# A change to a kernel

A Trainium2 kernel in raw Bass for eight cores. Each change is traced through the code before it is run; then its result is given, and at the end why.

## The inputs

From the reference program:

~~~python
kernel_name = 'mk_seq_preln_d1_jaxref_1024_80472a'
def setup_inputs(seed: int = 0):
    np.random.seed(seed)
    _w = jnp.asarray
    def _L0_attn_setup():
        import jax, jax.numpy as jnp
        import numpy as np
        B, S, D, H, DH, FF = (4, 4096, 1024, 16, 64, 4096)
        EPS = 1e-06
        def _layer_norm(x, g, b):
            m = jnp.mean(x, axis=-1, keepdims=True)
            v = jnp.mean(jnp.square(x - m), axis=-1, keepdims=True)
            return (x - m) * jax.lax.rsqrt(v + 1e-05) * g + b
        key = jax.random.key(seed)
        ks = jax.random.split(key, 8)
        s = 0.02
        return {'src': jax.random.normal(ks[0], (B, S, D), dtype=jnp.float32), 'Wq': jax.random.normal(ks[1], (D, H * DH), dtype=jnp.float32) * s, 'bq': jnp.zeros((H * DH,), jnp.float32), 'Wk': jax.random.normal(ks[2], (D, H * DH), dtype=jnp.float32) * s, 'bk': jnp.zeros((H * DH,), jnp.float32), 'Wv': jax.random.normal(ks[3], (D, H * DH), dtype=jnp.float32) * s, 'bv': jnp.zeros((H * DH,), jnp.float32), 'Wo': jax.random.normal(ks[4], (H * DH, D), dtype=jnp.float32) * s, 'bo': jnp.zeros((D,), jnp.float32), 'W1': jax.random.normal(ks[5], (D, FF), dtype=jnp.float32) * s, 'b1': jnp.zeros((FF,), jnp.float32), 'W2': jax.random.normal(ks[6], (FF, D), dtype=jnp.float32) * s, 'b2': jnp.zeros((D,), jnp.float32), 'g1': jnp.ones((D,), jnp.float32), 'be1': jnp.zeros((D,), jnp.float32), 'g2': jnp.ones((D,), jnp.float32), 'be2': jnp.zeros((D,), jnp.float32)}
    _L0_attn_in = _L0_attn_setup()
    def _L0_ffn_setup():
        import jax, jax.numpy as jnp
        import numpy as np
        R = 64
        key = jax.random.key(seed)
        k1, k2, k3 = jax.random.split(key, 3)
        B, S, D_IN, D_OUT = (8, 4096, 1024, 1024)
        x = jax.random.normal(k1, (B, S, D_IN), dtype=jnp.float32)
        weight = jax.random.normal(k2, (D_OUT, D_IN), dtype=jnp.float32) * (1.0 / np.sqrt(D_IN))
        disha = jax.random.normal(k3, (R, D_OUT), dtype=jnp.float32) * 0.01
        return {'x': x, 'weight': weight, 'disha': disha}
    _L0_ffn_in = _L0_ffn_setup()
    _d = {
        "L0_attn_src": _L0_attn_in["src"],
        "L0_attn_Wq": _L0_attn_in["Wq"],
        "L0_attn_bq": _L0_attn_in["bq"],
        "L0_attn_Wk": _L0_attn_in["Wk"],
        "L0_attn_bk": _L0_attn_in["bk"],
        "L0_attn_Wv": _L0_attn_in["Wv"],
        "L0_attn_bv": _L0_attn_in["bv"],
        "L0_attn_Wo": _L0_attn_in["Wo"],
        "L0_attn_bo": _L0_attn_in["bo"],
        "L0_attn_W1": _L0_attn_in["W1"],
        "L0_attn_b1": _L0_attn_in["b1"],
        "L0_attn_W2": _L0_attn_in["W2"],
        "L0_attn_b2": _L0_attn_in["b2"],
        "L0_attn_g1": _L0_attn_in["g1"],
        "L0_attn_be1": _L0_attn_in["be1"],
        "L0_attn_g2": _L0_attn_in["g2"],
        "L0_attn_be2": _L0_attn_in["be2"],
        "L0_ffn_weight": _L0_ffn_in["weight"],
        "L0_ffn_disha": _L0_ffn_in["disha"],
    }
    _x0 = _d["L0_attn_src"]
    _d["L0_attn_src"] = jax.random.normal(jax.random.fold_in(jax.random.key(seed), 1), (8, 4096, 1024), dtype=_x0.dtype)
    del _x0
    return _d
~~~

## The kernel

This version passes the check below. Parts that the changes do not touch are left out, as marked.

~~~python
import contextlib
import numpy as np
import ml_dtypes
import concourse.bass as bass
import concourse.mybir as mybir
from concourse.bass_utils import run_bass_kernel_spmd
F32 = mybir.dt.float32
BF16 = mybir.dt.bfloat16
U8 = mybir.dt.uint8
AF = mybir.ActivationFunctionType
ALU = mybir.AluOpType
S, D, P, T, H, DH, FF = 4096, 1024, 128, 32, 16, 64, 4096
NCH = D // P
NFCH = FF // P
NSUP = T // 2
LAG = 5
HALF = 512
EPS_LN = 1e-5
EPS_Z = 1e-6
BF = np.dtype(ml_dtypes.bfloat16)
def build_nc():
    nc = bass.Bass("TRN2", target_bir_lowering=False, dynamic_dma_scratch_size=2048)
    x_d = nc.dram_tensor("x", [S, D], F32, kind="ExternalInput").ap()
    wq_d = nc.dram_tensor("Wq", [D, D], F32, kind="ExternalInput").ap()
    wk_d = nc.dram_tensor("Wk", [D, D], F32, kind="ExternalInput").ap()
    wv_d = nc.dram_tensor("Wv", [D, D], F32, kind="ExternalInput").ap()
    wo_d = nc.dram_tensor("Wo", [D, D], F32, kind="ExternalInput").ap()
    w1_d = nc.dram_tensor("W1", [D, FF], F32, kind="ExternalInput").ap()
    w2_d = nc.dram_tensor("W2", [FF, D], F32, kind="ExternalInput").ap()
    wf_d = nc.dram_tensor("WfT", [D, D], F32, kind="ExternalInput").ap()
    dsh_d = nc.dram_tensor("disha2", [P, D], F32, kind="ExternalInput").ap()
    bqb_d = nc.dram_tensor("bqr", [P, D], F32, kind="ExternalInput").ap()
    bvc_d = nc.dram_tensor("bvc", [P, NCH], F32, kind="ExternalInput").ap()
    b1_d = nc.dram_tensor("b1c", [P, NFCH], F32, kind="ExternalInput").ap()
    bkb_d = nc.dram_tensor("bkr", [P, D], F32, kind="ExternalInput").ap()
    bob_d = nc.dram_tensor("bor", [P, D], F32, kind="ExternalInput").ap()
    b2b_d = nc.dram_tensor("b2r", [P, D], F32, kind="ExternalInput").ap()
    g1_d = nc.dram_tensor("g1r", [P, D], F32, kind="ExternalInput").ap()
    be1_d = nc.dram_tensor("be1r", [P, D], F32, kind="ExternalInput").ap()
    g2_d = nc.dram_tensor("g2r", [P, D], F32, kind="ExternalInput").ap()
    be2_d = nc.dram_tensor("be2r", [P, D], F32, kind="ExternalInput").ap()
    idb_d = nc.dram_tensor("identb", [P, P], BF16, kind="ExternalInput").ap()
    one_d = nc.dram_tensor("onesb", [P, P], BF16, kind="ExternalInput").ap()
    shr_d = nc.dram_tensor("shareb", [P, P], BF16, kind="ExternalInput").ap()
    out_d = nc.dram_tensor("out", [S, D], F32, kind="ExternalOutput").ap()
    q_d = nc.dram_tensor("q_s", [T, P, D], BF16, kind="Internal").ap()
    xb_d = nc.dram_tensor("xb_s", [T, P, D], F32, kind="Internal").ap()
    ARENA = 227072
    es = contextlib.ExitStack()
    with es:
        arena = es.enter_context(nc.sbuf_tensor("arena", [P, ARENA], U8))
        av = arena.ap()
        def VF(off, n):
            return av[:, off:off + 4 * n].bitcast(F32)
        def VB(off, n):
            return av[:, off:off + 2 * n].bitcast(BF16)
        def chunks(v):
            return v.rearrange("p (c s) -> p c s", c=NCH)
        w2_v = [VB(2048 * c, D) for c in range(NFCH)]
        REG = [65536 + 16384 * r for r in range(6)]
        w1_v = [chunks(VB(REG[j], NCH * D)) for j in range(4)]
        m_v = chunks(VB(REG[4], NCH * D))
        wf_v = chunks(VB(REG[5], NCH * D))
        wk_v = chunks(VB(REG[1], NCH * D))
        wv_v = chunks(VB(REG[4], NCH * D))
        wq_v = chunks(VB(REG[5], NCH * D))
        wo_v = chunks(VB(REG[2], NCH * D))
        W = 163840
# ... lines 69 to 129 left out
        psY = es.enter_context(nc.psum_tensor("psY", [P, 2048], F32))
        psH = es.enter_context(nc.psum_tensor("psH", [P, 1024], F32))
        psS = es.enter_context(nc.psum_tensor("psS", [P, 1024], F32))
        psK, psV = psY[:, 0:1024], psY[:, 1024:2048]
        ybank = [psY[:, 512 * k:512 * (k + 1)] for k in range(4)]
        hbank = [psH[:, 0:256], psH[:, 512:768]]
        sbank = [psS[:, 0:512], psS[:, 512:1024]]
        sbf = [psS.ap().bitcast(BF16)[:, 1024 * k:1024 * (k + 1)] for k in range(2)]
        hbf = [psH.ap().bitcast(BF16)[:, 1024 * k:1024 * (k + 1)] for k in range(2)]
        psT = sbf[1]
        def sema(name):
            return es.enter_context(nc.semaphore(name))
        s_id, s_const, s_rows = sema("id_in"), sema("const_in"), sema("rows_in")
        s_wk = [sema("wk_in%d" % w) for w in range(NCH)]
        s_wv = [sema("wv_in%d" % w) for w in range(NCH)]
        s_wq, s_wo = sema("wq_in"), sema("wo_in")
        s_w2, s_w2b, s_w1 = sema("w2_in"), sema("w2_in_last"), [sema("w1_in%d" % j) for j in range(4)]
        s_x = [sema("x_in%d" % k) for k in range(8)]
        s_x01, s_xeo, s_be2 = [sema("x0_out"), sema("x1_out")], sema("xe_out"), sema("be2_in")
        s_xbst = sema("xb_out")
        s_qst, s_qn = [sema("q_out0"), sema("q_out1")], [sema("q_in0"), sema("q_in1")]
        s_qt = [sema("qT0"), sema("qT1")]
        s_bq, s_g1, s_g2, s_bo, s_b2 = (sema("bq_in"), sema("g1_in"), sema("g2_in"),
                                        sema("bo_in"), sema("b2_in"))
        s_xs, s_xb = [sema("xs_in0"), sema("xs_in1")], sema("xb_in")
        s_wf, s_dsh = [sema("wf_in%d" % k) for k in range(3)], sema("dsh_in")
        s_out = [sema("out0"), sema("out1")]
        s_tr = [sema("srcT0"), sema("srcT1")]
        s_tx, s_tn = [sema("x1T0"), sema("x1T1")], [sema("nT0"), sema("nT1")]
        a_mem, a_bn, a_var, a_ln, a_rstd = (sema("a_mem"), sema("a_bn"), sema("a_var"),
                                            sema("a_ln"), sema("a_rstd"))
        a_src, a_tr, a_ev, a_k, a_v, a_z = (sema("a_src"), sema("a_tr"), sema("a_ev"),
                                            sema("a_k"), sema("a_v"), sema("a_z"))
        a_ke, a_kb, a_vb, a_kv, a_ks, a_xb = (sema("a_ke"), sema("a_kb"), sema("a_vb"),
                                              sema("a_kv"), sema("a_ks"), sema("a_xb"))
        a_q, a_qz, a_qe, a_qt = sema("a_q"), sema("a_qz"), sema("a_qe"), sema("a_qt")
        a_bq, a_bs, a_nmu, a_nma = sema("a_bq"), sema("a_bs"), sema("a_nmu"), sema("a_nma")
        f_hi, f_lo, f_kr, f_kc, f_kv, f_kvz = (
            sema("f_hi"), sema("f_lo"), sema("f_kr"), sema("f_kc"), sema("f_kv"), sema("f_kvz"))
        f_nm, f_m, f_me, f_md, f_pr, f_mem = (
            sema("f_nm"), sema("f_m"), sema("f_me"), sema("f_md"), sema("f_pr"), sema("f_mem"))
        b_h, b_g, b_y, b_yd = sema("b_h"), sema("b_g"), sema("b_y"), sema("b_yd")
        b_src, b_bo, b_at, b_t, b_bnt, b_mvt, b_rt = (sema("b_src"), sema("b_bo"), sema("b_at"),
                                                      sema("b_t"), sema("b_bnt"), sema("b_mvt"),
                                                      sema("b_rt"))
        b_gt, b_x1, b_x1b, b_b2, b_tx, b_xT = (sema("b_gt"), sema("b_x1"), sema("b_x1b"),
                                               sema("b_b2"), sema("b_tx"), sema("b_xT"))
        b_pr, b_den, b_de, b_rc, b_qh = (sema("b_pr"), sema("b_den"), sema("b_de"), sema("b_rc"),
                                         sema("b_qh"))
        b_qtr, b_qT = sema("b_qtr"), sema("b_qT")
        b_u, b_bnu, b_mvu, b_ru, b_gu, b_xa = (sema("b_u"), sema("b_bnu"), sema("b_mvu"),
                                               sema("b_ru"), sema("b_gu"), sema("b_xa"))
        b_bnx, b_mvx, b_rx, b_n, b_tn, b_nT, b_wf, b_o = (
            sema("b_bnx"), sema("b_mvx"), sema("b_rx"), sema("b_n"), sema("b_tn"), sema("b_nT"),
            sema("b_wf"), sema("b_o"))
        e_cen, e_tn, e_nT, s_oe = sema("e_cen"), sema("e_tn"), sema("e_nT"), sema("oe_out")
        b_ws, b_et, b_eu, b_ex = sema("b_ws"), sema("b_et"), sema("b_eu"), sema("b_ex")
        def home(j, sub):
            return slot[2 * (j % 3) + sub]
        def side(j):
            if j == NSUP - 1:
                return slot[2 * ((j + 1) % 3) + 1]
            return slot[2 * ((j + 2) % 3) + 1]
        def q_raw(j, sub):
            if j < 2:
                return slot[5].bitcast(BF16)[:, sub * D:(sub + 1) * D]
            return qf[1] if sub == 0 else home(j, 1).bitcast(BF16)[:, 0:D]
        def k_bank(t):
            return [psK, psV, psH.ap(), psK][t] if t < 4 else psK
        def v_bank(t):
            return [psV, psH.ap(), psK, psV, psK][t] if t < 5 else psV
        def eq(t):
            return eqj if t >= T - LAG else eqs
        def q_bank(t):
            return psV if t in (T - 4, T - 3, T - 1) else psS.ap()
        def q_val(t):
            return zfq if t < T - LAG else q_bank(t)
        def x_buf(t):
            return xe[t - 2] if 2 <= t < 8 else xbuf[t % 2]
        def x_sem(t):
            return s_x[t if t < 8 else t % 2]
        def x_done(eng, t):
            eng.wait_ge(x_sem(t), 16 if t < 8 else 16 * (t // 2 - 2))
        def k_buf(t):
            return kx[t - 2] if 2 <= t < 6 else kbf[t % 2]
        def z_buf(t):
            return zf1 if t in (1, 3, 5) else zf
        def e_buf(t):
            return ebf1 if t in (1, 3, 5) else ebf
        def k_free(eng, t, done):
            if t >= 8:
                eng.wait_ge(done, t - 1)
            elif t >= 6:
                eng.wait_ge(done, t - 5)
        def sync_a(sy):
            def x_load(t):
                if t >= 10:
                    sy.wait_ge(a_xb, t - 1)
                    sy.wait_ge(a_src, t - 1)
                elif t >= 8:
                    sy.wait_ge(s_x01[t - 8], 16)
                sy.dma_start(x_buf(t)[:, :], x_d[t * P:(t + 1) * P, :]).then_inc(x_sem(t), 16)
            def x_keep(t):
                sy.wait_ge(a_xb, t + 1)
                if t >= 8:
                    sy.dma_start(xb_d[t], xbst[:, :]).then_inc(s_xbst, 16)
                else:
                    sy.dma_start(xb_d[t], x_buf(t)[:, :]
                                 ).then_inc(s_x01[t] if t < 2 else s_xeo, 16)
            def src_turn(t):
                g, lo = t // 4, (t % 4) * P
                sy.wait_ge(a_src, t + 1)
                if t >= 8:
                    sy.wait_ge(a_q, t - 7)
                sy.dma_start_transpose(srcT[g % 2][:, :, lo:lo + P], srcbf[t % 2][:, :]
                                       ).then_inc(s_tr[t % 2], 16)
            x_load(0)
            sy.dma_start(identb[:, :], idb_d).then_inc(s_id, 16)
            x_load(1)
            x_load(2)
            sy.wait_ge(s_wk[4], 16)
            x_load(3)
            sy.dma_start(bk1b[:, :], bkb_d).then_inc(s_const, 16)
            x_load(4)
            x_load(5)
            sy.wait_ge(s_wv[5], 16)
            x_load(6)
            sy.dma_start(be2b[:, :], be2_d).then_inc(s_be2, 16)
            x_load(7)
            sy.dma_start(bq1b[:, :], bqb_d).then_inc(s_bq, 16)
            for dst, src in [(onesb, one_d), (b1c, b1_d), (bvc, bvc_d), (shareb, shr_d)]:
                sy.dma_start(dst[:, :], src).then_inc(s_rows, 16)
            x_keep(0)
            x_keep(1)
            src_turn(6)
            x_load(8)
            x_load(9)
            src_turn(7)
            for t in range(2, 6):
                x_keep(t)
            src_turn(8)
            x_keep(6)
            x_keep(7)
            for t in range(8, T):
                if t >= 9:
                    src_turn(t)
                x_keep(t)
                if t < T - 2:
                    x_load(t + 2)
        def pool_a(gp):
            def k_sum(t):
                gp.wait_ge(a_kb, t + 1)
                if t == 0:
                    gp.tensor_copy(kacc[:, :], kbf[0][:, :]).then_inc(a_ks, 1)
                else:
                    gp.wait_ge(a_ks, t)
                    gp.tensor_tensor(kacc[:, :], kacc[:, :], k_buf(t)[:, :],
                                     ALU.add).then_inc(a_ks, 1)
            def w2_load(c):
                gp.dma_start(w2_v[c][:, :], w2_d[c * P:(c + 1) * P, :]).then_inc(s_w2, 16)
            def w_load(t):
                if t == 20:
                    gp.wait_ge(s_xeo, 96)
                    gp.wait_ge(a_bs, 5)
                if t < 28:
                    w2_load(t - 6)
                if 8 <= t < 16:
                    w = t - 8
                    gp.dma_start(wo_v[:, w, :], wo_d[w * P:(w + 1) * P, :]).then_inc(s_wo, 16)
                elif 16 <= t < 24:
                    w = t - 16
                    gp.dma_start(w1_v[0][:, w, :],
                                 w1_d[w * P:(w + 1) * P, 0:D]).then_inc(s_w1[0], 16)
                elif 24 <= t < 29:
                    w2_load(t - 2)
            gp.wait_ge(s_x[0], 16)
            for w in range(NCH):
                gp.dma_start(wk_v[:, w, :], wk_d[w * P:(w + 1) * P, :]).then_inc(s_wk[w], 16)
            for w in range(NCH):
                gp.dma_start(wv_v[:, w, :], wv_d[w * P:(w + 1) * P, :]).then_inc(s_wv[w], 16)
            for w in range(NCH):
                gp.dma_start(wq_v[:, w, :], wq_d[w * P:(w + 1) * P, :]).then_inc(s_wq, 16)
            gp.wait_ge(a_kb, 4)
            for t in range(4):
                k_sum(t)
            for t in range(4, T - 2):
                k_sum(t)
                if t >= 6:
                    w_load(t)
            w2_load(27)
            w2_load(28)
        def q_exp(sc, t):
            if t < T - LAG:
                sc.wait_ge(a_qz, t + 1)
            else:
                sc.wait_ge(a_q, t + 1)
            if t >= 1:
                sc.wait_ge(a_qt, t)
            if t == T - LAG:
                sc.wait_ge(f_kr, 1)
            sc.activation(eq(t)[:, :], q_val(t), AF.Exp, bias=-1.0).then_inc(a_qe, 1)
        def q_store(eng, t):
            eng.wait_ge(a_qt, t + 1)
            eng.dma_start(q_d[t], qn[t % 2][:, :]).then_inc(s_qst[t % 2], 16)
        def act_a(sc):
            def rstd(t):
                sc.wait_ge(a_var, t + 1)
                sc.activation(r0c[:, t:t + 1], r0c[:, t:t + 1], AF.Ln, bias=EPS_LN).then_inc(a_ln, 1)
                sc.wait_ge(a_ln, t + 1)
                sc.activation(r0c[:, t:t + 1], r0c[:, t:t + 1], AF.Exp,
                              scale=-0.5).then_inc(a_rstd, 1)
            def k_exp(t):
                sc.wait_ge(a_z, t + 1)
                if t >= 6:
                    sc.wait_ge(a_kb, t)
                elif t >= 2:
                    sc.wait_ge(a_kb, t - 1)
                sc.activation(e_buf(t)[:, :], z_buf(t)[:, :], AF.Exp, bias=-1.0).then_inc(a_ke, 1)
            def v_out(t):
                sc.wait_ge(a_v, t + 1)
                if t >= 2:
                    sc.wait_ge(a_kv, t - 1)
                sc.activation(vbf[t % 2][:, :], v_bank(t), AF.Copy).then_inc(a_vb, 1)
            def evac(t):
                g, lo = t // 4, (t % 4) * P
                sc.wait_ge(a_tr, t + 1)
                sc.activation(srcT[g % 2][:, :, lo:lo + P], chunks(psT), AF.Copy).then_inc(a_ev, 1)
            def src_scaled(t):
                sc.wait_ge(a_nmu, t - 7)
                sc.wait_ge(a_rstd, t + 1)
                sc.activation(nma[t % 2][:, :], nmu[t % 2][:, :], AF.Identity,
                              scale=r0c[:, t:t + 1]).then_inc(a_nma, 1)
                sc.wait_ge(a_nma, t - 7)
                sc.wait_ge(s_tr[t % 2], 16 * (t // 2 - 3))
                sc.activation(srcbf[t % 2][:, :], x_buf(t)[:, :], AF.Identity,
                              bias=nma[t % 2][:, :], scale=r0c[:, t:t + 1]).then_inc(a_src, 1)
            sc.wait_ge(a_mem, 2)
            sc.activation(rx[0][:, :], ec[:, :], AF.Exp)
            for t in range(4):
                rstd(t)
                evac(t)
            for t in range(3):
                k_exp(t)
            rstd(4)
            k_exp(3)
            evac(4)
            rstd(5)
            k_exp(4)
            evac(5)
            k_exp(5)
            v_out(0)
            v_out(1)
            rstd(6)
            v_out(2)
            rstd(7)
            v_out(3)
            v_out(4)
            q_exp(sc, 0)
            v_out(5)
            rstd(8)
            src_scaled(8)
            q_store(sc, 0)
            for t in range(6, T):
                k_exp(t)
                q_exp(sc, t - LAG)
                if t == T - 1:
                    sc.wait_ge(f_nm, 1)
                    src_norm(sc, 0, 0)
                    src_norm(sc, 0, 1)
                v_out(t)
                if t + 3 < T:
                    rstd(t + 3)
                    src_scaled(t + 3)
                q_store(sc, t - LAG)
        def q_in(v, t):
            v.wait_ge(a_q, t + 1)
            if t == 0:
                v.wait_ge(a_bq, 1)
            else:
                v.wait_ge(a_qt, t)
            v.tensor_tensor(zfq[:, :], psS[:, :], bq1b[:, :], ALU.add).then_inc(a_qz, 1)
        def q_out(v, t):
            v.wait_ge(a_qe, t + 1)
            if t >= 2:
                v.wait_ge(s_qst[t % 2], 16 * (t // 2))
            elif t == 0:
                v.wait_ge(a_kb, 6)
            v.scalar_tensor_tensor(qn[t % 2][:, :], eq(t)[:, :], 1.0, q_val(t), ALU.min,
                                   ALU.max).then_inc(a_qt, 1)
        def bq_split(v, k):
            if k == 0:
                v.wait_ge(a_bq, 1)
                v.wait_ge(a_kv, 4)
                v.wait_ge(a_ks, 4)
                ii = v.tensor_copy(bqs[:, :], bq1b[:, :])
            elif k == 1:
                v.wait_ge(a_bs, 1)
                ii = v.tensor_tensor(bqt[:, :], bq1b[:, :], bqs[:, :], ALU.subtract)
            elif k == 2:
# ... lines 429 to 449 left out
        def dve_a(v):
            def stats(t):
                p = t % 2
                x_done(v, t)
                if t >= 2:
                    v.wait_ge(a_var, t - 1)
                v.bn_stats(bnst[p][:, 0, :], x_buf(t)[:, 0:512])
                v.bn_stats(bnst[p][:, 1, :], x_buf(t)[:, 512:1024]).then_inc(a_bn, 1)
                v.wait_ge(a_bn, t + 1)
                v.bn_aggr(mrc[:, :, t], bnst[p][:, :, :]).then_inc(a_var, 1)
                if t >= 8:
                    v.wait_ge(a_var, t + 1)
                    if t >= 10:
                        v.wait_ge(a_nma, t - 9)
                    v.tensor_scalar(nmu[p][:, :], m0c[:, t:t + 1], -1.0, None,
                                    ALU.mult).then_inc(a_nmu, 1)
            def norm(t):
                if t >= 2:
                    v.wait_ge(a_tr, t - 1)
                v.wait_ge(a_rstd, t + 1)
                v.tensor_scalar(srcbf[t % 2][:, :], x_buf(t)[:, :], m0c[:, t:t + 1],
                                r0c[:, t:t + 1], ALU.subtract, ALU.mult).then_inc(a_src, 1)
            def x_be2(t):
                if t == 0:
                    v.wait_ge(s_be2, 16)
                if t >= 9:
                    v.wait_ge(s_xbst, 16 * (t - 8))
                elif t < 8:
                    v.wait_ge(a_src, t + 1)
                v.tensor_tensor(xbst[:, :] if t >= 8 else x_buf(t)[:, :], x_buf(t)[:, :],
                                be2b[:, :], ALU.add).then_inc(a_xb, 1)
            def k_in(t):
                v.wait_ge(a_k, t + 1)
                if t >= 6:
                    v.wait_ge(a_kb, t)
                elif t >= 2:
                    v.wait_ge(a_kb, t - 1)
                elif t == 0:
                    v.wait_ge(a_mem, 4)
                v.tensor_tensor(z_buf(t)[:, :], k_bank(t), bk1b[:, :], ALU.add).then_inc(a_z, 1)
            def k_out(t):
                v.wait_ge(a_ke, t + 1)
                k_free(v, t, a_kv)
                k_free(v, t, a_ks)
                v.scalar_tensor_tensor(k_buf(t)[:, :], e_buf(t)[:, :], 1.0, z_buf(t)[:, :], ALU.min,
                                       ALU.max).then_inc(a_kb, 1)
            v.memset(ec[:, 0:1], EPS_LN).then_inc(a_mem, 1)
            v.memset(km1[:, 0:1], -1.0).then_inc(a_mem, 1)
            v.memset(mhc[:, 0:1], -0.5).then_inc(a_mem, 1)
            for t in range(4):
                stats(t)
                norm(t)
            v.wait_ge(s_const, 16)
            v.tensor_scalar(bk1b[:, :], bk1b[:, :], 1.0, None, ALU.add).then_inc(a_mem, 1)
            k_in(0)
            k_in(1)
            k_out(0)
            stats(4)
            k_in(2)
            norm(4)
            k_out(1)
            k_in(3)
            k_out(2)
            stats(5)
            norm(5)
            k_out(3)
            k_in(4)
            k_out(4)
            k_in(5)
            k_out(5)
            stats(6)
            norm(6)
            x_be2(0)
            x_be2(1)
            stats(7)
            norm(7)
            for t in range(2, 8):
                x_be2(t)
            v.wait_ge(s_bq, 16)
            v.tensor_scalar(bq1b[:, :], bq1b[:, :], 1.0, None, ALU.add).then_inc(a_bq, 1)
            q_in(v, 0)
            stats(8)
            q_out(v, 0)
            for t in range(6, T):
                k_in(t)
                if t < T - 2:
                    x_be2(t + 2)
                k_out(t)
                q_in(v, t - LAG)
                if t + 3 < T:
                    stats(t + 3)
                q_out(v, t - LAG)
                if 8 <= t < 13:
                    bq_split(v, t - 8)
                if t == T - 2:
                    last_prep(v)
        def q_half(te, t, nh):
            g, lo = t // 4, (t % 4) * P
            if t == 0 and nh == 0:
                te.wait_ge(s_wq, 16 * NCH)
                te.wait_ge(a_ev, 6)
            elif t <= T - LAG and nh == 0:
                te.wait_ge(a_qz, t)
            elif t == T - 4 and nh == 0:
                te.wait_ge(a_vb, T)
            elif t == T - 2 and nh == 0:
                te.wait_ge(b_qT, 2)
            elif t > T - 4 and nh == 0:
                te.wait_ge(a_qt, T - 3 if t == T - 3 else T - 2)
            late = t >= T - LAG
            if t == T - LAG and nh == 0:
                te.wait_ge(a_bs, 5)
            bank = q_bank(t)[:, nh * HALF:(nh + 1) * HALF]
            for w in range(NCH):
                ii = te.matmul(bank, srcT[g % 2][:, w, lo:lo + P],
                               wq_v[:, w, nh * HALF:(nh + 1) * HALF], start=(w == 0),
                               stop=(w == NCH - 1 and not late))
            if late:
                ii = te.matmul(bank, shareb[:, :], bqs[:, nh * HALF:(nh + 1) * HALF], start=False,
                               stop=True)
            if nh == 1:
                ii.then_inc(a_q, 1)
        def q_proj(te, t):
            q_half(te, t, 0)
            q_half(te, t, 1)
        def kv_sum(te, t):
            te.wait_ge(a_kb, t + 1)
            te.wait_ge(a_vb, t + 1)
            for c in range(NCH):
                ii = te.matmul(psH[:, c * P:(c + 1) * P], vbf[t % 2][:, c * P:(c + 1) * P],
                               k_buf(t)[:, c * P:(c + 1) * P],
                               start=(t == 0 and c in (0, 4)), stop=(t == T - 1 and c in (3, 7)))
            ii.then_inc(a_kv, 1)
        def pe_a(te):
            def src_tr(t):
                te.wait_ge(a_src, t + 1)
                if t >= 1:
                    te.wait_ge(a_ev, t)
                else:
                    te.wait_ge(s_id, 16)
                for c in range(NCH):
                    ii = te.transpose(psT[:, c * P:(c + 1) * P],
                                      srcbf[t % 2][:, c * P:(c + 1) * P], identb[:, :])
                ii.then_inc(a_tr, 1)
            def proj(t, ps, wgt, done):
                lo = (t % 4) * P
                for w in range(NCH):
                    for nh in range(2):
                        ii = te.matmul(ps[:, nh * 512:(nh + 1) * 512],
                                       srcT[(t // 4) % 2][:, w, lo:lo + P],
                                       wgt[:, w, nh * 512:(nh + 1) * 512],
                                       start=(w == 0), stop=(w == NCH - 1))
                ii.then_inc(done, 1)
            def part(t, w, ps, wgt, done):
                for nh in range(2):
                    ii = te.matmul(ps[:, nh * 512:(nh + 1) * 512],
                                   srcT[0][:, w, t * P:(t + 1) * P],
                                   wgt[:, w, nh * 512:(nh + 1) * 512],
                                   start=(w == 0), stop=(w == NCH - 1))
                if w == NCH - 1:
                    ii.then_inc(done, 1)
            def k_part(t, w):
                if w == 0:
                    te.wait_ge(a_ev, t + 1)
                part(t, w, k_bank(t), wk_v, a_k)
            def v_part(w):
                te.wait_ge(s_wv[w], 16)
                part(0, w, v_bank(0), wv_v, a_v)
                part(1, w, v_bank(1), wv_v, a_v)
            src_tr(0)
            for w in range(NCH):
                te.wait_ge(s_wk[w], 16)
                k_part(0, w)
                if w == 1:
                    src_tr(1)
                if w == 2:
                    for u in range(2):
                        k_part(1, u)
                if w >= 2:
                    k_part(1, w)
                if w == 3:
                    src_tr(2)
                if w == 4:
                    for u in range(4):
                        k_part(2, u)
                if w >= 4:
                    k_part(2, w)
            src_tr(3)
            te.wait_ge(a_ev, 4)
            te.wait_ge(a_z, 1)
            proj(3, k_bank(3), wk_v, a_k)
            te.wait_ge(a_z, 3)
            v_part(0)
            src_tr(4)
            v_part(1)
            te.wait_ge(a_ev, 5)
            te.wait_ge(a_z, 4)
            proj(4, psK, wk_v, a_k)
            v_part(2)
            v_part(3)
            src_tr(5)
            v_part(4)
            te.wait_ge(a_ev, 6)
            te.wait_ge(a_z, 5)
            proj(5, psK, wk_v, a_k)
            for w in range(5, NCH):
                v_part(w)
            te.wait_ge(a_z, 6)
            proj(2, v_bank(2), wv_v, a_v)
            te.wait_ge(a_vb, 2)
            kv_sum(te, 0)
            proj(3, v_bank(3), wv_v, a_v)
            kv_sum(te, 1)
            te.wait_ge(a_vb, 3)
            proj(4, v_bank(4), wv_v, a_v)
            kv_sum(te, 2)
            te.wait_ge(a_vb, 4)
            proj(5, v_bank(5), wv_v, a_v)
            kv_sum(te, 3)
            q_proj(te, 0)
            kv_sum(te, 4)
            for t in range(6, T):
                te.wait_ge(s_tr[t % 2], 16 * (t // 2 - 2))
                if t == 6:
                    te.wait_ge(a_vb, 5)
                te.wait_ge(a_z, t)
                proj(t, psK, wk_v, a_k)
                q_proj(te, t - LAG)
                te.wait_ge(a_vb, t)
                proj(t, psV, wv_v, a_v)
                kv_sum(te, t - 1)
        def x_in(sy, j, sub):
            sy.dma_start(home(j, sub)[:, :], x_d[(2 * j + sub) * P:(2 * j + sub + 1) * P, :]
                         ).then_inc(s_xs[sub], 16)
        def src_norm(sc, j, sub):
            t = 2 * j + sub
            sc.wait_ge(s_xs[sub], 16 * (j + 1))
            sc.activation(home(j, sub)[:, :], home(j, sub)[:, :], AF.Identity,
                          bias=nm0c[:, t:t + 1], scale=r0c[:, t:t + 1]).then_inc(b_src, 1)
        def bo_add(gp, j, sub):
            gp.wait_ge(b_src, 2 * j + sub + 1)
            gp.tensor_tensor(home(j, sub)[:, :], home(j, sub)[:, :], bob[:, :],
                             ALU.add).then_inc(b_bo, 1)
        def attn(te, j, sub, nh, bank):
            for c in range(NCH):
                if c == 0 and nh == 0 and j < 2:
                    te.wait_ge(b_qT, 2 * j + sub + 1)
                elif c == 0 and nh == 0:
                    te.wait_ge(s_qt[sub], 16 * (j - 1))
                ii = te.matmul(bank, qT[sub][:, c, :],
                               m_v[:, c, nh * HALF:(nh + 1) * HALF], start=(c == 0),
                               stop=(c == NCH - 1))
            ii.then_inc(b_at, 1)
        def t_add(v, j, sub, nh, bank):
            half = home(j, sub)[:, nh * HALF:(nh + 1) * HALF]
            v.wait_ge(b_at, 4 * j + 2 * sub + nh + 1)
            v.wait_ge(b_bo, 2 * j + sub + 1)
            v.tensor_tensor(half, bank, half, ALU.add).then_inc(b_t, 1)
        def t_stats(v, j, sub):
            n = 2 * j + sub + 1
            v.wait_ge(b_t, 2 * n)
            v.bn_stats(bnst[sub][:, 0, :], home(j, sub)[:, 0:512])
            v.bn_stats(bnst[sub][:, 1, :], home(j, sub)[:, 512:1024]).then_inc(b_bnt, 1)
            v.wait_ge(b_bnt, n)
            v.bn_aggr(mvt[sub][:, :], bnst[sub][:, :, :]).then_inc(b_mvt, 1)
        def t_rstd(gp, j, sub):
            gp.wait_ge(b_mvt, 2 * j + sub + 1)
            gp.tensor_scalar(rt[sub][:, :], mvt[sub][:, 1:2], EPS_LN, None,
                             ALU.add).then_inc(b_et, 1)
            gp.wait_ge(b_et, 2 * j + sub + 1)
            gp.tensor_tensor(rt[sub][:, :], rt[sub][:, :], mhc[:, :], ALU.pow).then_inc(b_rt, 1)
        def x1(v, j, sub):
            n, hm = 2 * j + sub + 1, home(j, sub)
            v.wait_ge(b_mvt, n)
            v.scalar_tensor_tensor(hm[:, :], hm[:, :], mvt[sub][:, 0:1], g1b[:, :], ALU.subtract,
                                   ALU.mult).then_inc(b_gt, 1)
            v.wait_ge(b_gt, n)
            v.wait_ge(b_rt, n)
            v.scalar_tensor_tensor(hm[:, :], hm[:, :], rt[sub][:, 0:1], be1b[:, :], ALU.mult,
                                   ALU.add).then_inc(b_x1, 1)
        def x1_cast(sc, j, sub):
            sc.wait_ge(b_x1, 2 * j + sub + 1)
            if j >= 2:
                if sub == 1:
                    sc.wait_ge(s_tx[0], 16 * (j - 1))
                else:
                    sc.wait_ge(s_tn[1], 16 * (j - 1))
            elif 2 * j + sub >= 1:
                sc.wait_ge(b_tx, 2 * j + sub)
            sc.activation(nb[:, :], home(j, sub)[:, :], AF.Copy).then_inc(b_x1b, 1)
        def b2_add(gp, j, sub):
            gp.wait_ge(b_x1b, 2 * j + sub + 1)
            gp.wait_ge(b_x1, 2 * j + sub + 1)
            gp.tensor_tensor(home(j, sub)[:, :], home(j, sub)[:, :], b2b[:, :],
                             ALU.add).then_inc(b_b2, 1)
        def x1_turn(sy, j, sub):
            sy.wait_ge(b_x1b, 2 * j + sub + 1)
            sy.wait_ge(b_h, NFCH * (j - 1))
            sy.dma_start_transpose(x1T[j % 2][:, :, sub * P:(sub + 1) * P], nb[:, :]
                                   ).then_inc(s_tx[sub], 16)
        def n_turn(sy, j, sub):
            sy.wait_ge(b_n, 2 * j + sub + 1)
            if 4 * j + 2 * sub > 0:
                sy.wait_ge(b_wf, 4 * j + 2 * sub)
            sy.dma_start_transpose(nT[:, :, :], nb[:, :]).then_inc(s_tn[sub], 16)
        def x1_tr(te, j, sub, bank):
            te.wait_ge(b_x1b, 2 * j + sub + 1)
            for c in range(NCH):
                ii = te.transpose(bank[:, c * P:(c + 1) * P], nb[:, c * P:(c + 1) * P],
                                  identb[:, :])
            ii.then_inc(b_tx, 1)
        def x1_out(sc, j, sub, bank):
            sc.wait_ge(b_tx, 2 * j + sub + 1)
            if j == 1:
                sc.wait_ge(b_qh, 4)
            sc.activation(x1T[j % 2][:, :, sub * P:(sub + 1) * P], chunks(bank),
                          AF.Copy).then_inc(b_xT, 1)
        def q_load(sy, j, sub):
            sy.dma_start(q_raw(j, sub)[:, :], q_d[2 * j + sub]).then_inc(s_qn[sub], 16)
        def q_turn(sy, j, sub):
            sy.wait_ge(b_qh, 2 * j + sub + 1)
            if sub == 1:
                sy.wait_ge(s_qt[0], 16 * (j - 1))
            sy.dma_start_transpose(qT[sub][:, :, :], q_raw(j, sub)[:, :]).then_inc(s_qt[sub], 16)
        def q_tr(te, j, sub):
            te.wait_ge(b_qh, 2 * j + sub + 1)
            if sub == 0:
                te.wait_ge(a_qt, T - 4 if j == 0 else T - 1)
            for c in range(NCH):
                ii = te.transpose(sbf[sub][:, c * P:(c + 1) * P],
                                  q_raw(j, sub)[:, c * P:(c + 1) * P], identb[:, :])
            ii.then_inc(b_qtr, 1)
        def q_tr_out(sc, j, sub):
            sc.wait_ge(b_qtr, 2 * j + sub + 1)
            if j == 1:
                sc.wait_ge(b_at, 2 * sub + 2)
            sc.activation(qT[sub][:, :, :], chunks(sbf[sub]), AF.Copy).then_inc(b_qT, 1)
        def q_den(v, j, sub, k, n, prod):
            v.tensor_reduce(zh[sub][:, k:k + n], prod.rearrange("p (h d) -> p h d", d=DH),
                            mybir.AxisListType.X, ALU.add).then_inc(b_den, 1)
# ... lines 790 to 832 left out
        def xb_in(sy, j, sub):
            sy.dma_start(side(j)[:, :], xb_d[2 * j + sub]).then_inc(s_xb, 16)
        def u_add(v, j, k):
            half = home(j, k // 2)[:, (k % 2) * HALF:(k % 2 + 1) * HALF]
            v.wait_ge(b_yd, 4 * j + k + 1)
            v.wait_ge(b_b2, 2 * j + k // 2 + 1)
            v.tensor_tensor(half, ybank[k], half, ALU.add).then_inc(b_u, 1)
        def u_stats(v, j, sub):
            n = 2 * j + sub + 1
            v.wait_ge(b_u, 2 * n)
            v.bn_stats(bnst[2 + sub][:, 0, :], home(j, sub)[:, 0:512])
            v.bn_stats(bnst[2 + sub][:, 1, :], home(j, sub)[:, 512:1024]).then_inc(b_bnu, 1)
            v.wait_ge(b_bnu, n)
            v.bn_aggr(mvu[sub][:, :], bnst[2 + sub][:, :, :]).then_inc(b_mvu, 1)
        def u_rstd(gp, j, sub):
            gp.wait_ge(b_mvu, 2 * j + sub + 1)
            gp.tensor_scalar(ru[sub][:, :], mvu[sub][:, 1:2], EPS_LN, None,
                             ALU.add).then_inc(b_eu, 1)
            gp.wait_ge(b_eu, 2 * j + sub + 1)
            gp.tensor_tensor(ru[sub][:, :], ru[sub][:, :], mhc[:, :], ALU.pow).then_inc(b_ru, 1)
        def u_gain(v, j, sub):
            hm = home(j, sub)
            if j == 0 and sub == 0:
                v.wait_ge(s_g2, 16)
            v.wait_ge(b_mvu, 2 * j + sub + 1)
            v.scalar_tensor_tensor(hm[:, :], hm[:, :], mvu[sub][:, 0:1], g2b[:, :], ALU.subtract,
                                   ALU.mult).then_inc(b_gu, 1)
# ... lines 860 to 871 left out
        def x_rstd(gp, j, sub):
            gp.wait_ge(b_mvx, 2 * j + sub + 1)
            gp.tensor_scalar(rx[sub][:, :], mvx[sub][:, 1:2], EPS_LN, None,
                             ALU.add).then_inc(b_ex, 1)
            gp.wait_ge(b_ex, 2 * j + sub + 1)
            gp.tensor_tensor(rx[sub][:, :], rx[sub][:, :], mhc[:, :], ALU.pow).then_inc(b_rx, 1)
# ... lines 878 to 888 left out
        def final(te, j, sub, nh, bank):
            te.wait_ge(s_tn[sub], 16 * (j + 1))
            for c in range(NCH):
                ii = te.matmul(bank, nT[:, c, :], wf_v[:, c, nh * HALF:(nh + 1) * HALF],
                               start=(c == 0), stop=(c == NCH - 1))
            ii.then_inc(b_wf, 1)
        def o_add(v, j, sub, nh, bank):
            half = home(j, sub)[:, nh * HALF:(nh + 1) * HALF]
            v.wait_ge(b_wf, 4 * j + 2 * sub + nh + 1)
            v.tensor_tensor(half, bank, half, ALU.add).then_inc(b_o, 1)
        def o_store(sy, j, sub):
            t = 2 * j + sub
            sy.wait_ge(b_o, 2 * t + 2)
            sy.dma_start(out_d[t * P:(t + 1) * P, :], home(j, sub)[:, :]).then_inc(s_out[sub], 16)
        mpair = [psH.ap(), psK]
        zring = [slot[4][:, 0:HALF], slot[4][:, HALF:D], nTf]
        M_DVE = [5, 7]
        M_ACT = [c for c in range(NCH) if c not in M_DVE]
        def m_done(eng, c):
            if c in M_ACT:
                eng.wait_ge(f_me, M_ACT.index(c) + 1)
            else:
                eng.wait_ge(f_md, M_DVE.index(c) + 1)
        def wf_in(sy, h):
            c, lo = h // 2, HALF * (h % 2)
            sy.dma_start(zring[h % 3], wf_d[c * P:(c + 1) * P, lo:lo + HALF]
                         ).then_inc(s_wf[h % 3], 16)
# ... lines 916 to 947 left out
        def pool_f(gp):
            gp.dma_start(bob[:, :], bob_d).then_inc(s_bo, 16)
            gp.wait_ge(a_k, T)
            for w in range(NCH):
                gp.dma_start(w1_v[1][:, w, :],
# ... lines 953 to 957 left out
            gp.wait_ge(s_xbst, 16 * (T - 8))
            gp.wait_ge(a_z, T)
            for sub in range(2):
                gp.wait_ge(s_qn[sub], 16)
# ... lines 962 to 967 left out
        def act_f(sc):
            def m_out(c):
                sc.wait_ge(f_m, c + 1)
                sc.activation(m_v[:, c, :], mpair[c % 2], AF.Copy).then_inc(f_me, 1)
            def rstd_0(sub):
                n = sub + 1
                sc.wait_ge(b_mvt, n)
                sc.activation(rt[sub][:, :], mvt[sub][:, 1:2], AF.Ln, bias=EPS_LN).then_inc(b_et, 1)
                sc.wait_ge(b_et, n)
                sc.activation(rt[sub][:, :], rt[sub][:, :], AF.Exp, scale=-0.5).then_inc(b_rt, 1)
            sc.wait_ge(f_kr, 1)
            sc.activation(ksr[:, :], psK, AF.Copy).then_inc(f_kc, 1)
            q_exp(sc, T - 5)
            for c in range(4):
# ... lines 982 to 997 left out
        def dve_f(v):
            def m_out(c):
                v.wait_ge(f_m, c + 1)
                v.tensor_copy(m_v[:, c, :], mpair[c % 2]).then_inc(f_md, 1)
            kvp, kzp, ztmp, ksp = chunks(psH), chunks(kvz), chunks(zf), chunks(psK)
            v.wait_ge(s_rows, 64)
            v.wait_ge(f_kc, 1)
# ... lines 1005 to 1027 left out
            v.wait_ge(s_g1, 32)
            t_add(v, 0, 0, 0, psH[:, 0:HALF])
            t_add(v, 0, 0, 1, psH[:, HALF:D])
            t_stats(v, 0, 0)
            t_add(v, 0, 1, 0, ybank[0])
# ... lines 1033 to 1048 left out
        def pe_f(te):
# ... lines 1050 to 1062 left out
            def attn_00(nh):
                if nh == 0:
                    te.wait_ge(b_qT, 1)
                    m_done(te, NCH - 2)
                    m_done(te, NCH - 1)
                for c in range(NCH):
                    ii = te.matmul(psH[:, nh * HALF:(nh + 1) * HALF], qT[0][:, c, :],
                                   m_v[:, c, nh * HALF:(nh + 1) * HALF],
                                   start=(c == 0), stop=(c == NCH - 1))
                ii.then_inc(b_at, 1)
            sums = (kahi, kalo, kbf[0], kbf[1])
            te.wait_ge(f_lo, 1)
            te.wait_ge(s_rows, 64)
            te.wait_ge(a_z, T)
            te.wait_ge(a_kb, T - 1)
            for part in sums:
                if part is kbf[1]:
                    te.wait_ge(a_kb, T)
                for nh in range(2):
                    ii = te.matmul(psK[:, nh * 512:(nh + 1) * 512], onesb[:, :],
                                   part[:, nh * 512:(nh + 1) * 512], start=(part is kahi),
                                   stop=(part is kbf[1]))
            ii.then_inc(f_kr, 1)
            kv_sum(te, T - 1)
            q_proj(te, T - 5)
            m_proj(0)
# ... lines 1089 to 1162 left out
            def w_sum(h):
                c, lo = h // 2, HALF * (h % 2)
                gp.wait_ge(s_wf[h % 3], 16 * (h // 3 + 1))
                if h == 0:
                    gp.wait_ge(s_dsh, 16)
                gp.tensor_tensor(wf_v[:, c, lo:lo + HALF], zring[h % 3], dsh2[:, lo:lo + HALF],
                                 ALU.add).then_inc(b_ws, 1)
# ... lines 1170 to 1217 left out
        LAST = NSUP - 1
        EARLY = NFCH - len(hL)
        def h_buf(n):
            c = n - NFCH * LAST
            return hL[c - EARLY] if c >= EARLY else hT[n % 3]
        def y_done(n):
            return n + 1 - (n + 1) // NFCH
        def act_b(sc, i):
            pre, post, far = i + 1 < NSUP, i >= 1, i + 2 < NSUP
# ... lines 1227 to 1317 left out
        def pe_b(te, i):
            pre, post, far = i + 1 < NSUP, i >= 1, i + 2 < NSUP
            for c in range(NFCH):
# ... lines 1321 to 1383 left out
                if c == 24 and not post:
                    te.wait_ge(b_t, 8)
                    x1_tr(te, 1, 1, sbf[1])
        eF = [[psH[:, 0:512], psH[:, 512:1024]], [ybank[0], ybank[1]]]
        def sync_e(sy):
            sy.wait_ge(b_xa, 2 * LAST + 1)
# ... lines 1390 to 1402 left out
        def pool_e(gp):
            for sub in range(2):
                x_rstd(gp, LAST, sub)
        def act_e(sc):
            def rstd(sub):
                n = 2 * LAST + sub + 1
                sc.wait_ge(b_mvu, n)
                sc.activation(ru[sub][:, :], mvu[sub][:, 1:2], AF.Ln, bias=EPS_LN).then_inc(b_eu, 1)
                sc.wait_ge(b_eu, n)
                sc.activation(ru[sub][:, :], ru[sub][:, :], AF.Exp, scale=-0.5).then_inc(b_ru, 1)
            sc.wait_ge(b_x1, 2 * LAST + 1)
            sc.activation(rt[0][:, :], ec[:, :], AF.Exp)
            rstd(0)
            for sub in range(2):
                if sub == 1:
                    rstd(1)
                for nh in range(2):
                    sc.wait_ge(e_tn, 2 * sub + nh + 1)
# ... lines 1421 to 1427 left out
            def sums(sub):
                n, hm = 2 * LAST + sub + 1, home(LAST, sub)
                for nh in range(2):
                    u_add(v, LAST, 2 * sub + nh)
                    v.wait_ge(b_u, 4 * LAST + 2 * sub + nh + 1)
                    ii = v.bn_stats(bnst[2 + sub][:, nh, :], hm[:, nh * HALF:(nh + 1) * HALF])
                ii.then_inc(b_bnu, 1)
                v.wait_ge(b_bnu, n)
                v.bn_aggr(mvu[sub][:, :], bnst[2 + sub][:, :, :]).then_inc(b_mvu, 1)
            def centre(sub):
                v.wait_ge(b_mvx, 2 * LAST + sub + 1)
                if sub == 0:
                    v.wait_ge(s_tn[1], 16 * LAST)
                for nh in range(2):
                    v.tensor_scalar(nbL[sub][:, nh * HALF:(nh + 1) * HALF],
                                    home(LAST, sub)[:, nh * HALF:(nh + 1) * HALF],
                                    mvx[sub][:, 0:1], None, ALU.subtract).then_inc(e_cen, 1)
            def scaled(sub):
                for nh in range(2):
                    half = home(LAST, sub)[:, nh * HALF:(nh + 1) * HALF]
                    v.wait_ge(b_wf, 4 * LAST - 2 + 4 * sub + nh + 1)
                    if nh == 0:
                        v.wait_ge(b_rx, 2 * LAST + sub + 1)
                    v.scalar_tensor_tensor(half, eF[sub][nh], rx[sub][:, 0:1], half, ALU.mult,
                                           ALU.add).then_inc(b_o, 1)
# ... lines 1453 to 1501 left out
        with nc.Block("main", no_gpsimd_drain=True) as blk:
            @blk.sync
            def _(sy):
                sync_a(sy)
                sync_f(sy)
                for i in range(NSUP):
                    sync_b(sy, i)
                sync_e(sy)
            @blk.gpsimd
            def _(gp):
                pool_a(gp)
                pool_f(gp)
                for i in range(NSUP):
                    pool_b(gp, i)
                pool_e(gp)
            @blk.scalar
            def _(sc):
                act_a(sc)
                act_f(sc)
                for i in range(NSUP):
                    act_b(sc, i)
                act_e(sc)
            @blk.vector
            def _(v):
                dve_a(v)
                dve_f(v)
                for i in range(NSUP):
                    dve_b(v, i)
                dve_e(v)
            @blk.tensor
            def _(te):
                pe_a(te)
                pe_f(te)
                for i in range(NSUP):
                    pe_b(te, i)
                pe_e(te)
    return nc
def kernel(**inputs):
    x = np.asarray(inputs["L0_attn_src"], dtype=np.float32)
    B = x.shape[0]
    w = {k: np.asarray(v, dtype=np.float32) for k, v in inputs.items()}
    def rows(name):
        return np.ascontiguousarray(np.broadcast_to(w[name], (P, D)))
    def cols(name, n):
        return np.ascontiguousarray(w[name].reshape(n, P).T)
    shared = {
        "Wq": w["L0_attn_Wq"], "Wk": w["L0_attn_Wk"], "Wv": w["L0_attn_Wv"],
# ... lines 1549 to 1567 left out
    out = np.stack([np.asarray(r["out"]) for r in res.results], axis=0)
    return out.astype(np.float32)
~~~

## The check

Each version is built for the chip and then run in the instruction-level simulator with its race detector on. The run must end, and the outputs must be finite and agree with the reference within bounds. A version can fail by a data race, a semaphore race, a deadlock, NaN or inf, wrong values, a read of memory that it has not written, or a refusal by the build. The simulator fills memory that was never written with NaN and refuses most reads of bytes that still belong to an earlier tile. The race detector takes semaphore waits and drains, with what follows from them, as order. Queue order serves between TensorE's matmuls and transposes, except in the row-tile case below; on another engine it does not order a compute instruction's write after an earlier compute instruction's read, whatever the distance. It also counts as data races, when nothing orders them, two engines on one PSUM bank and 32-partition quadrant, reads included; two matmuls from different row tiles of one tiling mode into one bank and quadrant; and two Pool instructions in which different Q7 cores both read or both write the same 16 partitions, the cores being counted from each operand's start partition. A wait on an engine's compute instruction covers its earlier compute instructions. Most reads of SBUF or PSUM bytes last written under another tensor's name are refused, padding included.

## Change 1, to the kernel above

~~~diff
--- before.py
+++ after.py
@@ -195,9 +195,9 @@
                 return slot[5].bitcast(BF16)[:, sub * D:(sub + 1) * D]
             return qf[1] if sub == 0 else home(j, 1).bitcast(BF16)[:, 0:D]
         def k_bank(t):
-            return [psK, psV, psH.ap(), psK][t] if t < 4 else psK
+            return [psK, psV, psH.ap()][t % 3] if t < 6 else psK
         def v_bank(t):
-            return [psV, psH.ap(), psK, psV, psK][t] if t < 5 else psV
+            return [psK, psV][t % 2] if t < 6 else psV
         def eq(t):
             return eqj if t >= T - LAG else eqs
         def q_bank(t):
@@ -252,10 +252,10 @@
             sy.dma_start(bk1b[:, :], bkb_d).then_inc(s_const, 16)
             x_load(4)
             x_load(5)
-            sy.wait_ge(s_wv[5], 16)
+            sy.wait_ge(s_wv[3], 16)
             x_load(6)
+            x_load(7)
             sy.dma_start(be2b[:, :], be2_d).then_inc(s_be2, 16)
-            x_load(7)
             sy.dma_start(bq1b[:, :], bqb_d).then_inc(s_bq, 16)
             for dst, src in [(onesb, one_d), (b1c, b1_d), (bvc, bvc_d), (shareb, shr_d)]:
                 sy.dma_start(dst[:, :], src).then_inc(s_rows, 16)
@@ -302,9 +302,9 @@
                                  w1_d[w * P:(w + 1) * P, 0:D]).then_inc(s_w1[0], 16)
                 elif 24 <= t < 29:
                     w2_load(t - 2)
-            gp.wait_ge(s_x[0], 16)
             for w in range(NCH):
                 gp.dma_start(wk_v[:, w, :], wk_d[w * P:(w + 1) * P, :]).then_inc(s_wk[w], 16)
+            gp.wait_ge(s_x[4], 16)
             for w in range(NCH):
                 gp.dma_start(wv_v[:, w, :], wv_d[w * P:(w + 1) * P, :]).then_inc(s_wv[w], 16)
             for w in range(NCH):
@@ -365,18 +365,22 @@
                               bias=nma[t % 2][:, :], scale=r0c[:, t:t + 1]).then_inc(a_src, 1)
             sc.wait_ge(a_mem, 2)
             sc.activation(rx[0][:, :], ec[:, :], AF.Exp)
-            for t in range(4):
-                rstd(t)
-                evac(t)
-            for t in range(3):
+            rstd(0)
+            evac(0)
+            rstd(1)
+            rstd(2)
+            evac(1)
+            evac(2)
+            rstd(3)
+            evac(3)
+            rstd(4)
+            k_exp(0)
+            evac(4)
+            k_exp(1)
+            rstd(5)
+            evac(5)
+            for t in range(2, 6):
                 k_exp(t)
-            rstd(4)
-            k_exp(3)
-            evac(4)
-            rstd(5)
-            k_exp(4)
-            evac(5)
-            k_exp(5)
             v_out(0)
             v_out(1)
             rstd(6)
@@ -502,20 +506,20 @@
             v.wait_ge(s_const, 16)
             v.tensor_scalar(bk1b[:, :], bk1b[:, :], 1.0, None, ALU.add).then_inc(a_mem, 1)
             k_in(0)
+            stats(4)
             k_in(1)
+            norm(4)
             k_out(0)
-            stats(4)
+            stats(5)
             k_in(2)
-            norm(4)
+            norm(5)
             k_out(1)
             k_in(3)
             k_out(2)
-            stats(5)
-            norm(5)
+            k_in(4)
             k_out(3)
-            k_in(4)
+            k_in(5)
             k_out(4)
-            k_in(5)
             k_out(5)
             stats(6)
             norm(6)
@@ -612,10 +616,6 @@
                 if w == 0:
                     te.wait_ge(a_ev, t + 1)
                 part(t, w, k_bank(t), wk_v, a_k)
-            def v_part(w):
-                te.wait_ge(s_wv[w], 16)
-                part(0, w, v_bank(0), wv_v, a_v)
-                part(1, w, v_bank(1), wv_v, a_v)
             src_tr(0)
             for w in range(NCH):
                 te.wait_ge(s_wk[w], 16)
@@ -634,38 +634,22 @@
                         k_part(2, u)
                 if w >= 4:
                     k_part(2, w)
-            src_tr(3)
-            te.wait_ge(a_ev, 4)
-            te.wait_ge(a_z, 1)
-            proj(3, k_bank(3), wk_v, a_k)
-            te.wait_ge(a_z, 3)
-            v_part(0)
-            src_tr(4)
-            v_part(1)
-            te.wait_ge(a_ev, 5)
-            te.wait_ge(a_z, 4)
-            proj(4, psK, wk_v, a_k)
-            v_part(2)
-            v_part(3)
-            src_tr(5)
-            v_part(4)
-            te.wait_ge(a_ev, 6)
-            te.wait_ge(a_z, 5)
-            proj(5, psK, wk_v, a_k)
-            for w in range(5, NCH):
-                v_part(w)
+            for t in range(3, 6):
+                src_tr(t)
+                te.wait_ge(a_ev, t + 1)
+                te.wait_ge(a_z, t - 2)
+                proj(t, k_bank(t), wk_v, a_k)
+            for w in range(NCH):
+                te.wait_ge(s_wv[w], 16)
+                for t in range(2):
+                    if w == 0:
+                        te.wait_ge(a_z, t + 4)
+                    part(t, w, v_bank(t), wv_v, a_v)
             te.wait_ge(a_z, 6)
-            proj(2, v_bank(2), wv_v, a_v)
-            te.wait_ge(a_vb, 2)
-            kv_sum(te, 0)
-            proj(3, v_bank(3), wv_v, a_v)
-            kv_sum(te, 1)
-            te.wait_ge(a_vb, 3)
-            proj(4, v_bank(4), wv_v, a_v)
-            kv_sum(te, 2)
-            te.wait_ge(a_vb, 4)
-            proj(5, v_bank(5), wv_v, a_v)
-            kv_sum(te, 3)
+            for t in range(2, 6):
+                te.wait_ge(a_vb, t - 1)
+                proj(t, v_bank(t), wv_v, a_v)
+                kv_sum(te, t - 2)
             q_proj(te, 0)
             kv_sum(te, 4)
             for t in range(6, T):
~~~

### Trace

**Step 1. Hunks in order.**
- `k_bank`: t = 0..5 becomes psK, psV, psH, psK, psV, psH; t >= 6 stays psK.
- `v_bank`: t = 0..5 becomes psK, psV, psK, psV, psK, psV; t >= 6 stays psV.
- `sync_a`: waits s_wv[3] instead of s_wv[5]; `x_load(7)` moves ahead of the be2 load.
- `pool_a`: the s_x[0] wait goes; an s_x[4] wait now stands before the Wv loads.
- `act_a`: rstd, evac and k_exp for tiles 0..5 are reordered.
- `dve_a`: stats, norm, k_in and k_out for tiles 0..5 are reordered.
- `pe_a`: `v_part` is removed; K projections 3..5 form a loop, V for 0 and 1 is interleaved over w, and V 2..5 runs with kv_sum.

**Step 2. Do the DMA queues form a cycle?**
Pool issues all wk loads with no wait, so s_wk[4] always arrives. Sync then issues x3, bk, x4, x5. Pool's `gp.wait_ge(s_x[4], 16)` is met by `x_load(4)`, which stands before `sy.wait_ge(s_wv[3], 16)`. The wv loads then go out and sync goes on. There is no cycle.
s_x[4] receives one increment, because `x_sem` reuses only indices 0 and 1 for t >= 8. The wait therefore has one meaning.
The dropped s_x[0] wait protected no read: DVE has its own `x_done`. PE waits each s_wk[w] and each s_wv[w] before the matching matmuls. The destinations wk (REG[1]), wv (REG[4]) and wq (REG[5]) are distinct. The offsets of xe, be2b and bq1b are in omitted lines, but the old order too put only a weight load before them, not a compute wait.

**Step 3. ACT against DVE and PE for tiles 0..3: can the new order stick?**
- rstd(0) needs stats(0); norm(0) follows; src_tr(0) follows; evac(0) follows.
- rstd(1) needs stats(1), which DVE issues after norm(0). norm(1) follows, then stats(2).
- rstd(2) now precedes evac(1). Its a_var >= 3 comes from stats(2), behind norm(1), which needs only a_rstd 2. It is met.
- norm(2) needs a_tr >= 1 and a_rstd >= 3, both met.
- evac(1) needs src_tr(1), which PE issues after w = 1. evac(2) needs src_tr(2), issued after w = 3; that needs a_src 3 and a_ev 2, and evac(1) stands before evac(2).
- rstd(3) stands after evac(2). DVE's norm(3) waits for it, but nothing evac(2) needs lies behind norm(3).
- evac(3) needs src_tr(3), after the wk loop. That loop waits on weights and a_ev 1, 2, 3 only. It closes.

**Step 4. Tiles 4 and 5.**
DVE: k_in0, stats4, k_in1, norm4, k_out0, stats5, k_in2, norm5, k_out1, k_in3, k_out2, k_in4, k_out3, k_in5, k_out4, k_out5.
- rstd(4) needs a_var 5. stats(4) stands behind k_in(0), which needs a_k 1. Met.
- norm(4) needs a_tr >= 3 and a_rstd 5. Met.
- k_exp(0) needs a_z 1, then k_out(0) can run.
- evac(4) needs src_tr(4). PE first runs proj(3), waiting a_ev 4 and a_z 1, then waits a_src 5 from norm(4). Met.
- k_exp(1) needs a_z 2 from k_in(1). rstd(5) needs stats(5), which precedes k_in(2). Met.
- norm(5) needs a_tr >= 4 and a_rstd 6; src_tr(5) runs after proj(4) (a_ev 5, a_z 2). evac(5) follows.
- k_exp(2) needs a_z 3 and a_kb 1; k_out(2) follows k_in(3). k_exp(3) needs a_z 4 and a_kb 2. k_in(4) needs a_kb 3, from k_out(2). k_in(5) needs a_kb 4, from k_out(3) just ahead, and a_k 6 from proj(5), which waits only a_z 3 and a_ev 6.
Every producer stands ahead of its consumer, so these queues drain.

**Step 5. Buffer reuse under the new order.**
zf: k_in(2) writes it after a_kb 1. k_out(0) is complete then, and it had waited a_ke 1, so k_exp(0) has read too. zf1: k_in(3) needs a_kb 2; k_in(5) needs a_kb 4. ebf and ebf1: k_exp(t) waits a_kb t-1, hence k_out(t-2) has read.
bnst[0] in stats(4) waits a_var 3, so aggr(2) is done; stats(5) waits a_var 4. srcbf[0] in norm(4) waits a_tr 3 (src_tr(2) done), and srcbf[1] in norm(5) waits a_tr 4. These are semaphore orders, not queue order, so a DVE write after a DVE read is covered.

**Step 6. PSUM in the K phase.**
Three parallel groups use psK, psV, psH, each two banks, each starting with its own `start=(w == 0)`.
- proj(3) into psK: a_z >= 1, so k_in(0) has read it.
- proj(4) into psV: a_z >= 2, k_in(1) done.
- proj(5) into psH: a_z >= 3, k_in(2) done.
The loop's `te.wait_ge(a_z, t - 2)` gives exactly 1, 2, 3. psT is psS's second bank; src_tr(t) waits a_ev t.

**Step 7. PSUM in the V phase.**
At w = 0, t = 0 writes psK after a_z 4 (k_in(3) read psK); t = 1 writes psV after a_z 5 (k_in(4) read psV). The last w increments a_v once per tile, in tile order.
Then a_z 6: k_in(5) has read psH before kv_sum(0) writes it.
- t = 2: a_vb 1, v_out(0) has left psK. kv_sum(0) follows; its start at c = 0 and c = 4 clears both psH banks.
- t = 3: a_vb 2, psV free. t = 4: a_vb 3, psK free of v_out(2). t = 5: a_vb 4, psV free of v_out(3).
Does anything else start a group in psH while KV accumulates? No: `v_bank` no longer names psH and K has moved to psK by t = 6, so the bits survive.
- t = 6: the retained `te.wait_ge(a_vb, 5)` covers v_out(4) on psK, and `te.wait_ge(a_vb, t)` = 6 covers v_out(5) on psV.
A middle trip, t = 16, uses psK and psV as before; so does t = 31.

**Step 8. V-phase progress.**
v_out(2) waits a_v 3 and a_kv 1; kv_sum(0) needs only a_kb 1 and a_vb 1. proj(4) then waits v_out(2). ACT places rstd(6) after v_out(1) and rstd(7) after v_out(2); DVE reaches stats(6) after k_out(5), and stats(7) behind norm(6). x_be2(0) needs s_be2, issued on sync before any x_keep.
kv_sum(3) needs a_vb 4. q_proj(0) follows, then q_in(0), q_exp(0) and v_out(5). kv_sum(4) needs a_vb 5, given before q_exp(0). vbf reuse is held by a_kv t-1. No cycle appears.

**Step 9. Removed waits and data.**
The removed a_ev 4, 5, 6 and a_z 1, 3, 4, 5 waits reappear as a_ev t+1, a_z t-2 and a_z t+4. q_proj(0) still waits a_ev 6 before overwriting psT. src_turn(8) overwrites tile 0's srcT columns after a_q 1, which follows V projection 0 on PE.

**Step 10. Forecast.**
No fault was followed to failure. The riskiest new accesses are the V groups re-entering psK and psV right behind the K reads; `te.wait_ge(a_z, t + 4)` closes them, and `te.wait_ge(a_z, 6)` closes kv_sum's entry to psH. The remaining doubt is aliasing in the unprinted arena lines. A pass is expected.

Verdict before the run: it passes the check (chance of passing: 92 in 100).

### Result

The version passed the check.

## Why change 1 passed

A near version deadlocked:

~~~text
DeadlockException: Deadlock detected!
simulate(): machine quiescent with 5 timeline(s) still parked — deadlock:
  Core 0: DVE waits for an instruction of its own.
  Core 0: DVE is stuck at I-4009 (EventSemaphore, just before kernel.py:493): a_kb (Sem178) is 0 and must be >= 1. DVE I-4015 (TensorScalarPtr, kernel.py:498) would add 1, but comes 6 instructions after this wait, on the same engine; 31 more instructions would add to it.
[cut]
~~~

From that version to this one:

~~~diff
--- before.py
+++ after.py
@@ -510,8 +510,8 @@
             k_in(1)
             norm(4)
+            k_out(0)
             stats(5)
             k_in(2)
             norm(5)
-            k_out(0)
             k_out(1)
             k_in(3)
~~~

The likeliest place to break was the new DVE order for tiles 0 to 5. The rule comes from the code: `k_in(t)` for t from 2 to 5 runs `v.wait_ge(a_kb, t - 1)`, because `zf` and `zf1` are shared and the earlier `k_out` must have read them. Only `k_out` on DVE adds to `a_kb`, so `k_out(t - 2)` must stand ahead of `k_in(t)` on that queue.

In the passing version `k_out(0)` follows `norm(4)` and precedes `k_in(2)`, so `a_kb` can reach 1. Its own needs are met earlier: `k_in(0)` gives `a_z` 1, and ACT issues `k_exp(0)` before `evac(4)`. The later pairs hold too: `k_out(1)` precedes `k_in(3)`, `k_out(2)` precedes `k_in(4)`, and `k_out(3)` precedes `k_in(5)`.

The near version had `k_out(0)` after `norm(5)`, behind `k_in(2)`. Its message says just that: DVE waits for its own instruction, I-4009 needs `a_kb` >= 1 while it is 0, and I-4015 would add 1 six instructions later. I-4009 is the wait in `k_in(2)`, the one printed DVE wait for `a_kb` >= 1, and I-4015 is `k_out(0)`: in the near order the `k_in(2)` add, the three instructions of `norm(5)`, the `a_ke` wait and then `k_out(0)` make the six. The kernel before the change also had `k_out(0)` ahead of `k_in(2)`.

On a chip. No chip run of this version is shown, and a pass in the simulator leaves that open.

The trace in hindsight. The forecast was right. Step 4 decided it by listing DVE as "norm4, k_out0, stats5, k_in2", though it never tied `k_in(2)` to its wait; step 5 named "a_kb 1" only for reuse of `zf`.

Step 3 is false in "That loop waits on weights and a_ev 1, 2, 3 only": `src_tr(1)` and `src_tr(2)` inside the loop also wait `a_src` 2 and 3. Norms 1 and 2 supply those, so its conclusion stands.

Step 10 placed the risk in PSUM re-entry; the near run broke in the DVE order. Step 2 left the arena offsets open, as they are not printed; the clean run found no fault there in the simulator.

To carry over. When statements are reordered on one engine's queue, list each wait whose increments come only from that same queue and check that enough of the incrementing instructions stand ahead of it.
